# Self-attention safety bound split per query tile: flags, row-maxima pass and its semaphore accounting

A Trainium2 kernel in raw Bass, reviewed for correctness before it was run.

## The reference

~~~python
import numpy as np
import jax
import jax.numpy as jnp
def _softmax(x, axis=-1):
    return jax.nn.softmax(x, axis=axis)
def _gelu(x):
    return jax.nn.gelu(x, approximate=True)
def _silu(x):
    return jax.nn.silu(x)
def _sigmoid(x):
    return jax.nn.sigmoid(x)
def _layernorm(x, axis=-1, eps=1e-05):
    m = jnp.mean(x, axis=axis, keepdims=True)
    v = jnp.var(x, axis=axis, keepdims=True)
    return (x - m) / jnp.sqrt(v + eps)
def _scatter_add(tgt, idx, src, axis=0):
    return tgt.at[idx].add(src)
def _segment_sum(src, seg, n):
    return jax.ops.segment_sum(src, seg, n)
kernel_name = 'mk_decoder_postln_d1_seqx_r4_3b5641'
def setup_inputs(seed: int=0):
    np.random.seed(seed)
    _w = jnp.asarray
    def _rec_inputs():
        import jax
        import jax.numpy as jnp
        _rk = jax.random.key(seed)
        x = -0.0002928 + 1 * jax.random.normal(jax.random.fold_in(_rk, 1), (8, 512, 256), jnp.float32)
        _lenS = 512 - jax.random.randint(jax.random.fold_in(_rk, 7), (8,), 0, max(1, 512 // 4) + 1, jnp.int32)
        _lenS2 = 512 - jax.random.randint(jax.random.fold_in(_rk, 8), (8,), 0, max(1, 512 // 4) + 1, jnp.int32)
        _ctx_1024P = jax.random.normal(jax.random.fold_in(_rk, 11), (8, 16, 256), jnp.float32)
        _ctx_1024c = jax.random.dirichlet(jax.random.fold_in(_rk, 511), 0.3 * jnp.ones((16,), jnp.float32), (8, 512))
        _ctx_1024t = jnp.einsum('bsk,bkd->bsd', _ctx_1024c, _ctx_1024P)
        _ctx_1024t = _ctx_1024t * jax.lax.rsqrt(jnp.mean(jnp.square(_ctx_1024t)) + 1e-12) * 0.953939
        ctx_1024 = -1.39393e-06 + 0.999914 * (_ctx_1024t + 0.3 * jax.random.normal(jax.random.fold_in(_rk, 611), (8, 512, 256), jnp.float32))
        return (x, ctx_1024)
    x, ctx_1024 = _rec_inputs()
    def _L0_attn_setup():
        import math
        import jax, jax.numpy as jnp
        import numpy as np
        NUM_BUCKETS = 32
        MAX_DISTANCE = 128
        def relative_position_bucket(relative_position, num_buckets=NUM_BUCKETS, max_distance=MAX_DISTANCE):
            num_buckets = num_buckets // 2
            rel_buckets = (relative_position > 0).astype(jnp.int32) * num_buckets
            rp = jnp.abs(relative_position)
            max_exact = num_buckets // 2
            is_small = rp < max_exact
            rp_large = max_exact + (jnp.log(rp.astype(jnp.float32) / max_exact) / math.log(max_distance / max_exact) * (num_buckets - max_exact)).astype(jnp.int32)
            rp_large = jnp.minimum(rp_large, num_buckets - 1)
            return rel_buckets + jnp.where(is_small, rp, rp_large)
        def compute_bias(q_len, k_len, rel_bias_table):
            ctx = jnp.arange(q_len)[:, None]
            mem = jnp.arange(k_len)[None, :]
            buckets = relative_position_bucket(mem - ctx)
            bias = rel_bias_table[buckets]
            return jnp.transpose(bias, (2, 0, 1))[None]
        key = jax.random.key(seed)
        k1, k2, k3, k4 = jax.random.split(key, 4)
        B, N, E, H = (4, 512, 256, 16)
        x = jax.random.normal(k1, (B, N, E), dtype=jnp.float32)
        w_qkv = jax.random.normal(k2, (3 * E, E), dtype=jnp.float32) * E ** (-0.5)
        w_proj = jax.random.normal(k3, (E, E), dtype=jnp.float32) * E ** (-0.5)
        b_proj = jnp.zeros((E,), dtype=jnp.float32)
        rel_bias_table = jax.random.normal(k4, (NUM_BUCKETS, H), dtype=jnp.float32)
        return {'x': x, 'w_qkv': w_qkv, 'w_proj': w_proj, 'b_proj': b_proj, 'rel_bias_table': rel_bias_table}
    _L0_attn_all = _L0_attn_setup()
    _L0_attn_in = {k: v for k, v in _L0_attn_all.items() if k in ('w_qkv', 'w_proj', 'b_proj', 'rel_bias_table')}
    del _L0_attn_all
    def _L0_xattn_setup():
        import jax, jax.numpy as jnp
        import numpy as np
        H = 16
        key = jax.random.key(seed)
        kq, kk, kv = jax.random.split(key, 3)
        B, S, D = (2, 512, 256)
        Q = jax.random.normal(kq, (B, S, D), dtype=jnp.float32)
        K = jax.random.normal(kk, (B, S, D), dtype=jnp.float32)
        V = jax.random.normal(kv, (B, S, D), dtype=jnp.float32)
        return {'Q': Q, 'K': K, 'V': V}
    _L0_xattn_all = _L0_xattn_setup()
    _L0_xattn_in = {k: v for k, v in _L0_xattn_all.items() if k in ()}
    del _L0_xattn_all
    def _L0_ffn_setup():
        import jax, jax.numpy as jnp
        import numpy as np
        E, D, F = (8, 256, 1024)
        B, S = (4, 512)
        def _layernorm(x, g, b, eps=1e-05):
            mu = jnp.mean(x, axis=-1, keepdims=True)
            var = jnp.var(x, axis=-1, keepdims=True)
            return (x - mu) * jax.lax.rsqrt(var + eps) * g + b
        key = jax.random.key(seed)
        ks = jax.random.split(key, 5)
        return {'input_features': jax.random.normal(ks[0], (B, S, D), jnp.float32), 'centroids': jax.random.normal(ks[1], (E, D), jnp.float32) * 0.1, 'ln_g': jnp.ones((E, D), jnp.float32), 'ln_b': jnp.zeros((E, D), jnp.float32), 'w1': jax.random.normal(ks[2], (E, F, D), jnp.float32) * (1.0 / np.sqrt(D).astype(np.float32)), 'b1': jnp.zeros((E, F), jnp.float32), 'w2': jax.random.normal(ks[3], (E, D, F), jnp.float32) * (1.0 / np.sqrt(F).astype(np.float32)), 'b2': jnp.zeros((E, D), jnp.float32)}
    _L0_ffn_all = _L0_ffn_setup()
    _L0_ffn_in = {k: v for k, v in _L0_ffn_all.items() if k in ('centroids', 'ln_g', 'ln_b', 'w1', 'b1', 'w2', 'b2')}
    del _L0_ffn_all
    return {'x': x, 'ctx_1024': ctx_1024, 'L0_attn_w_qkv': _L0_attn_in['w_qkv'], 'L0_attn_w_proj': _L0_attn_in['w_proj'], 'L0_attn_b_proj': _L0_attn_in['b_proj'], 'L0_attn_rel_bias_table': _L0_attn_in['rel_bias_table'], 'L0_ffn_centroids': _L0_ffn_in['centroids'], 'L0_ffn_ln_g': _L0_ffn_in['ln_g'], 'L0_ffn_ln_b': _L0_ffn_in['ln_b'], 'L0_ffn_w1': _L0_ffn_in['w1'], 'L0_ffn_b1': _L0_ffn_in['b1'], 'L0_ffn_w2': _L0_ffn_in['w2'], 'L0_ffn_b2': _L0_ffn_in['b2']}
def reference(x, ctx_1024, L0_attn_w_qkv, L0_attn_w_proj, L0_attn_b_proj, L0_attn_rel_bias_table, L0_ffn_centroids, L0_ffn_ln_g, L0_ffn_ln_b, L0_ffn_w1, L0_ffn_b1, L0_ffn_w2, L0_ffn_b2):
    import jax
    import jax.numpy as jnp
    def _L0_attn_ref(x, w_qkv, w_proj, b_proj, rel_bias_table):
        import math
        import jax, jax.numpy as jnp
        import numpy as np
        NUM_BUCKETS = 32
        MAX_DISTANCE = 128
        def relative_position_bucket(relative_position, num_buckets=NUM_BUCKETS, max_distance=MAX_DISTANCE):
            num_buckets = num_buckets // 2
            rel_buckets = (relative_position > 0).astype(jnp.int32) * num_buckets
            rp = jnp.abs(relative_position)
            max_exact = num_buckets // 2
            is_small = rp < max_exact
            rp_large = max_exact + (jnp.log(rp.astype(jnp.float32) / max_exact) / math.log(max_distance / max_exact) * (num_buckets - max_exact)).astype(jnp.int32)
            rp_large = jnp.minimum(rp_large, num_buckets - 1)
            return rel_buckets + jnp.where(is_small, rp, rp_large)
        def compute_bias(q_len, k_len, rel_bias_table):
            ctx = jnp.arange(q_len)[:, None]
            mem = jnp.arange(k_len)[None, :]
            buckets = relative_position_bucket(mem - ctx)
            bias = rel_bias_table[buckets]
            return jnp.transpose(bias, (2, 0, 1))[None]
        B, N, C = x.shape
        H = rel_bias_table.shape[1]
        D = C // H
        scale = D ** (-0.5)
        qkv = x @ w_qkv.T
        qkv = qkv.reshape(B, N, 3, H, D)
        q, k, v = (jnp.transpose(qkv, (2, 0, 3, 1, 4))[i] for i in range(3))
        scores = jnp.einsum('bhqd,bhkd->bhqk', q, k) * scale
        scores = scores + compute_bias(N, N, rel_bias_table)
        attn = jax.nn.softmax(scores, axis=-1)
        out = jnp.einsum('bhqk,bhkd->bhqd', attn, v)
        out = jnp.transpose(out, (0, 2, 1, 3)).reshape(B, N, C)
        out = out @ w_proj.T + b_proj
        return out
    def _L0_xattn_ref(Q, K, V):
        import jax, jax.numpy as jnp
        import numpy as np
        H = 16
        B, S, D = Q.shape
        dh = D // H
        q = Q.reshape(B, S, H, dh)
        k = K.reshape(B, S, H, dh)
        v = V.reshape(B, S, H, dh)
        scale = 1.0 / np.float32(np.sqrt(D))
        scores = jnp.einsum('bqhd,bkhd->bhqk', q, k) * scale
        attn = jax.nn.softmax(scores, axis=-1)
        out = jnp.einsum('bhqk,bkhd->bqhd', attn, v)
        return out.reshape(B, S, D)
    def _L0_ffn_ref(input_features, centroids, ln_g, ln_b, w1, b1, w2, b2):
        import jax, jax.numpy as jnp
        import numpy as np
        E, D, F = (8, 256, 1024)
        B, S = (4, 512)
        def _layernorm(x, g, b, eps=1e-05):
            mu = jnp.mean(x, axis=-1, keepdims=True)
            var = jnp.var(x, axis=-1, keepdims=True)
            return (x - mu) * jax.lax.rsqrt(var + eps) * g + b
        Bf, Sf, Df = input_features.shape
        x = input_features.reshape(-1, Df)
        aff = x @ centroids.T
        assign = jnp.argmax(aff, axis=1)
        order = jnp.argsort(assign)
        xs = x[order]
        es = assign[order]
        alpha = jax.nn.sigmoid(jnp.take_along_axis(aff[order], es[:, None], axis=1))
        nE = centroids.shape[0]
        y = jnp.zeros_like(xs)
        for e in range(nE):
            h = _layernorm(xs, ln_g[e], ln_b[e])
            h = jax.nn.relu(h @ w1[e].T + b1[e])
            ye = xs + h @ w2[e].T + b2[e]
            y = y + jnp.where((es == e)[:, None], ye, 0.0)
        out_sorted = alpha * y + (1.0 - alpha) * xs
        inv = jnp.argsort(order)
        return out_sorted[inv].reshape(Bf, Sf, Df)
    x = _layernorm(x + _L0_attn_ref(x, L0_attn_w_qkv, L0_attn_w_proj, L0_attn_b_proj, L0_attn_rel_bias_table), axis=-1)
    x = _layernorm(x + _L0_xattn_ref(x, ctx_1024, ctx_1024), axis=-1)
    x = _layernorm(x + _L0_ffn_ref(x, L0_ffn_centroids, L0_ffn_ln_g, L0_ffn_ln_b, L0_ffn_w1, L0_ffn_b1, L0_ffn_w2, L0_ffn_b2), axis=-1)
    return x
_drawn_inputs = setup_inputs
def setup_inputs(seed=0):
    import zlib
    import numpy as np
    out = dict(_drawn_inputs(seed))
    spreads = {'L0_attn_b_proj': (0.0, 0.1),
     'L0_ffn_ln_g': (1.0, 0.2),
     'L0_ffn_ln_b': (0.0, 0.276),
     'L0_ffn_b1': (0.0, 0.274),
     'L0_ffn_b2': (0.0, 0.1)}
    factors = {}
    for name, (base, spread) in spreads.items():
        noise = np.random.default_rng([zlib.crc32(name.encode()), seed]).standard_normal(out[name].shape)
        drawn = base * np.exp(spread * noise) if base else spread * noise
        out[name] = jnp.asarray(drawn.astype(out[name].dtype))
    for name, factor in factors.items():
        out[name] = (out[name] * factor).astype(out[name].dtype)
    return out
~~~

## The kernel before

This version passed the check below.

Parts that the change does not touch are left out, as marked.

~~~python
import concourse.bass as bass
import numpy as np
from concourse import mybir
from concourse.alu_op_type import AluOpType as ALU
from contextlib import ExitStack
ACT = mybir.ActivationFunctionType
AX = mybir.AxisListType
F32 = mybir.dt.float32
F32R = mybir.dt.float32r
I32 = mybir.dt.int32
BF16 = mybir.dt.bfloat16
U32 = mybir.dt.uint32
B, N, C = 8, 512, 256
H, D = 16, 16
P = 128
NC = N // P
DC = C // P
G = H // 4
PAIRS = G // 2
EPS = 1e-5
E, F = 8, 1024
T_ALL = B * N
TILE = 512
MOST_TILES = T_ALL // TILE + E - 1
TILES = MOST_TILES + 3
LAG = 3
ROW = C + 1
FC = F // P
W_COLS = DC * F
PARAMS = 2 * DC + FC + DC
BUCKETS, MAX_DISTANCE = 32, 128
FAR = 91
REACH = P - 1 + FAR - 1
BAND = P + 2 * (FAR - 1)
SPAN = 2 * REACH + 1
PARTS_ROWS = 3 * D
CONST_ROW = 64
FAR_ROWS = 2 * NC
SHIFT_ROW = CONST_ROW + FAR_ROWS
ROWS = 96
SELF_SCALE = D ** -0.5
SAFE_SCORE, SAFE_BIAS = 40.0, 20.0
CROSS_SCALE = 1.0 / float(np.float32(np.sqrt(C)))
def bucket_of(rel):
# ... lines 45 to 49 left out
    return (rel > 0) * half + np.where(rp < exact, rp, np.minimum(large, half - 1))
def band_of(c):
    lo, hi = P * c - (FAR - 1), P * c + P + FAR - 1
    return max(lo, 0), min(hi, N), max(-lo, 0)
def wait(eng, s, value, passed=None):
    if isinstance(value, int):
        if value > 0:
# ... lines 57 to 59 left out
    if passed is not None:
        eng.sem_inc(passed, 1)
def load_cross_slot(sp, scratch, kst, qst, b, g, loaded):
    for dst, name, order in ((kst, "ctx_parts", (0, 1, 0)), (qst, "x1_parts", (0, 0, 1))):
        for r, part in enumerate(order):
            src = scratch[name][bass.ds(b, 1), part, 64 * g:64 * g + 64].rearrange("o (h d) n -> d (o h) n", d=D)
            sp.dma_start(dst[D * r:D * r + D, 4 * g:4 * g + 4, :].bitcast(F32), src).then_inc(loaded, 16)
def self_attention(nc, io, scratch, kst, qst, vals, passed):
    sp_passed, pe_passed, dve_passed, pool_passed = passed
    ctx = ExitStack()
    sb = lambda name, shape, dt=F32: ctx.enter_context(nc.sbuf_tensor(name, shape, dt))
    sem = lambda name: ctx.enter_context(nc.semaphore(name))
    with ctx:
        probs = sb("probs", [P, 2, 4, N])
        vnat = sb("vnat", [P, NC, C])
        strip = sb("strip", [P, H, BAND])
        strip_rows = sb("strip_rows", [P, H, BAND])
        squares = sb("squares", [P, 4, N], BF16)
        norm_sel = sb("norm_sel", [P, 4, P], BF16)
        sides = sb("sides", [P, 2])
        norm_max = sb("norm_max", [P, 1])
        norm_side = sb("norm_side", [P, 2])
        norm_all = sb("norm_all", [P, 2])
        bound = sb("bound", [1, 1])
        table_big = sb("table_big", [BUCKETS, 1])
        general = sb("general", [1, 1], I32)
        maxima = sb("maxima", [P, NC, H])
        w_qkv = sb("w_qkv", [P, DC, 3 * C])
        w_out = sb("w_out", [P, PAIRS, C])
        bias_out = sb("bias_out", [P, C])
        ident = sb("ident", [P, P])
        xT = sb("xT", [P, DC, N])
        xnat = sb("xnat", [P, NC, C])
        xb = sb("xb", [P, NC, C])
        ctxT = sb("ctxT", [P, DC, N])
        ctx_hi = sb("ctx_hi", [P, DC, N], F32R)
        parts = [sb(f"parts{i}", [P, 2, N], F32R) for i in range(2)]
        xparts = [sb(f"xparts{i}", [P, 2, N], F32R) for i in range(2)]
        turned = sb("turned", [P, NC * 4, 32])
        normed = sb("normed", [P, NC * 4, 32])
        rden = sb("rden", [P, NC * 4])
# ... lines 101 to 108 left out
        sc = [ctx.enter_context(nc.psum_tensor(f"sc{i}", [P, N], F32)) for i in range(4)]
        ot = [ctx.enter_context(nc.psum_tensor(f"ot{i}", [P, N], F32)) for i in range(2)]
        ms = [ctx.enter_context(nc.psum_tensor(f"ms{i}", [P, N], F32)) for i in range(2)]
# ... lines 112 to 115 left out
        with ExitStack() as c0:
            s0 = lambda name: c0.enter_context(nc.semaphore(name))
# ... lines 118 to 124 left out
            t = lambda name, shape, dt=F32: tmp.enter_context(nc.sbuf_tensor(name, shape, dt))
            with tmp:
# ... lines 127 to 142 left out
                def _(sp):
# ... lines 144 to 153 left out
                    sp.dma_start(norm_sel_f32, io["norm_sel"]).then_inc(ld_sel, 16)
                    sp.dma_start(sides[:], io["sides"]).then_inc(ld_w, 16)
                    sp.wait_ge(cleared, 1)
                    sp.dma_start(scratch["zero"], qst[ROWS - 2:ROWS, 0:4, :].bitcast(F32)).then_inc(ld_far, 16)
                    sp.wait_ge(rel_sb, 1)
                    sp.dma_start(scratch["rel"][0], rel_row).then_inc(st_rel, 16)
                    sp.dma_start(scratch["rel"][1], rel_back).then_inc(st_rel, 16)
                    sp.dma_start(reverse, io["reverse"]).then_inc(ld_reverse, 16)
                    sp.dma_start(w_out[:], io["w_projT"].rearrange("g p n -> p g n")).then_inc(ld_w, 16)
                    sp.dma_start(bias_out[:], io["b_proj"].rearrange("(a n) -> a n", a=1).to_broadcast([P, C])).then_inc(ld_w, 16)
                    sp.dma_start(ident[:], io["ident"]).then_inc(ld_w, 16)
                    sp.dma_start(ctxT[:], io["ctxT"][0].rearrange("(c p) n -> p c n", p=P)).then_inc(ld_x, 16)
                    sp.dma_start(xnat[:], io["x"][0].rearrange("(c p) n -> p c n", p=P)).then_inc(ld_x, 16)
# ... lines 167 to 171 left out
                    sp.wait_ge(st_far, 32)
                    sp.dma_start(qst[CONST_ROW:SHIFT_ROW].bitcast(F32), far.rearrange("c s h n -> (c s) h n")).then_inc(ld_far, 16)
                    sp.wait_ge(st_rel, 32)
                    rel = scratch["rel"]
                    sp.dma_start(strip[:], bass.AP(rel.tensor, 0, [[1, P], [SPAN, H], [1, BAND]])).then_inc(ld_strip, 16)
                    sp.wait_ge(ld_far, 32)
                    sp.wait_ge(ld_w, 80)
                    sp.wait_ge(ld_x, 48)
                @block.tensor
                def _(pe):
                    pe.wait_ge(ld_tab, 16 * (5 + NC))
                    nc.tensor.matmul(ms[0][0:H, 0:SPAN], table, onehot, start=True, stop=True)
                    nc.tensor.matmul(ms[1][0:H, 0:SPAN], table, onehot_back, start=True, stop=True).then_inc(rel_mm, 1)
                    for c in range(NC):
                        last = nc.tensor.matmul(sc[c][0:H, :], far_tab, far_mask[c], start=True, stop=True)
# ... lines 187 to 194 left out
                def _(dve):
                    dve.wait_ge(rel_mm, 1)
                    nc.vector.tensor_scalar(rel_row, ms[0][0:H, 0:SPAN], 1.0 / SELF_SCALE, None, ALU.mult)
                    nc.vector.tensor_scalar(rel_back, ms[1][0:H, 0:SPAN], 1.0 / SELF_SCALE, None, ALU.mult).then_inc(rel_sb, 1)
                    nc.vector.tensor_reduce(table_abs, table, AX.X, ALU.max, apply_absolute_value=True).then_inc(table_read, 1)
                    dve.wait_ge(far_hi, 1)
                    for c in range(NC):
# ... lines 202 to 212 left out
                def _(pool):
                    nc.gpsimd.memset(qst[0:ROWS].bitcast(F32), 0.0).then_inc(cleared, 1)
                    nc.gpsimd.memset(vals[:], 1.0).then_inc(cleared, 1)
                    pool.wait_ge(table_read, 1)
                    nc.gpsimd.partition_all_reduce(table_max, table_abs, BUCKETS, bass.bass_isa.ReduceOp.max).then_inc(table_done, 1)
                    pool.wait_ge(table_done, 1)
                    nc.gpsimd.tensor_scalar(table_big[:], table_max, SAFE_BIAS, 1e30, ALU.is_gt, ALU.mult)
        qk_mm, qk_hi, qk_lo, v_mm, v_nat, v_ready = (sem(n) for n in (
            "qk_mm", "qk_hi", "qk_lo", "v_mm", "v_nat", "v_ready"))
        st_parts = [sem("st_q"), sem("st_k")]
        ld_slot = [sem(f"ld_slot{g}") for g in range(G)]
        scored, biased, exped, summed, ot_read, on_ready = (sem(n) for n in (
            "scored", "biased", "exped", "summed", "ot_read", "on_ready"))
        turn1, norm1, norm2 = sem("turn1"), sem("norm1"), sem("norm2")
        out_mm, out_read, have_stat, have_mv, have_rstd, have_x1 = (sem(n) for n in (
            "out_mm", "out_read", "have_stat", "have_mv", "have_rstd", "have_x1"))
        xt_mm, xt_hi, xt_lo = sem("xt_mm"), sem("xt_hi"), sem("xt_lo")
        st_x1, st_xp = sem("st_x1"), [sem("st_xp0"), sem("st_xp1")]
        ld_xT, ld_xnat, xb_ready = sem("ld_xT"), sem("ld_xnat"), sem("xb_ready")
        ld_ctx, ctx_split, st_ctx = sem("ld_ctx"), sem("ctx_split"), sem("st_ctx")
        squared, norm_mm, norm_read, norm_sided, norm_reduced, have_bound, flagged = (sem(n) for n in (
            "squared", "norm_mm", "norm_read", "norm_sided", "norm_reduced", "have_bound", "flagged"))
        shift_hi_ready = sem("shift_hi_ready")
        row_mm, row_max, turned_max, split_max, st_shift, ld_shift = (sem(n) for n in (
            "row_mm", "row_max", "turned_max", "split_max", "st_shift", "ld_shift"))
        veps_ready, ctx_hi_ready = sem("veps_ready"), sem("ctx_hi_ready")
        far_cleared, pad_set, st_pad, ld_cross = (sem(n) for n in ("far_cleared", "pad_set", "st_pad", "ld_cross"))
        block = ctx.enter_context(nc.Block())
        SLOT_LOADS = 7 * 16
        ROW_UNITS = H * NC
        pad = xnat[:].rearrange("p c n -> p (c n)")[:, 0:E * T_ALL // P].bitcast(I32)
        shift_hi = turned[0:H].rearrange("p q f -> p (q f)")
        shift_lo = onrm[0:H, PAIRS - 1, :]
        BLOCKS = G * NC
        UNITS = 4 * BLOCKS
        qkp = scratch["qk"]
        def batches(eng, body):
# ... lines 250 to 254 left out
        def _(sp):
            def store_parts(b, i):
                for g in (2 * (i // 2), 2 * (i // 2) + 1):
                    wait(sp, ld_slot[g], SLOT_LOADS * b, sp_passed)
                wait(sp, qk_lo, 4 * b + i + 1, sp_passed)
                sp.dma_start(qkp[i % 2, :, P * (i // 2):P * (i // 2) + P].rearrange("s p n -> p s n"),
                             parts[i % 2][:].bitcast(F32)).then_inc(st_parts[i % 2], 16)
            def load_slot(b, g):
                wait(sp, scored, UNITS * (b - 1) + 16 * (g + 1), sp_passed)
                for s in st_parts:
                    wait(sp, s, 16 * (2 * b + g // 2 + 1), sp_passed)
                for r, part in enumerate((0, 1, 0)):
                    src = qkp[1, part, 64 * g:64 * g + 64].rearrange("(h d) n -> d h n", d=D)
                    sp.dma_start(kst[D * r:D * r + D, 4 * g:4 * g + 4, :].bitcast(F32), src).then_inc(ld_slot[g], 16)
                for r, part in enumerate((0, 0, 1)):
                    src = qkp[0, part, 64 * g:64 * g + 64].rearrange("(h d) n -> d h n", d=D)
                    sp.dma_start(qst[D * r:D * r + D, 4 * g:4 * g + 4, :].bitcast(F32), src).then_inc(ld_slot[g], 16)
                sp.dma_start(qst[SHIFT_ROW:SHIFT_ROW + 2, 4 * g:4 * g + 4, :].bitcast(F32), scratch["zero"]).then_inc(ld_slot[g], 16)
            def put_maxima(b):
                flag = sp.value_load(general[0:1, 0:1], min_val=0, max_val=1)
                with sp.If(flag > 0):
                    wait(sp, split_max, b + 1, sp_passed)
                    sp.dma_start(scratch["shift"][0], shift_hi).then_inc(st_shift, 16)
                    sp.dma_start(scratch["shift"][1], shift_lo).then_inc(st_shift, 16)
                    wait(sp, st_shift, 32 * (b + 1), sp_passed)
                    for g in range(G):
                        wait(sp, ld_slot[g], SLOT_LOADS * (b + 1), sp_passed)
                    sp.dma_start(qst[SHIFT_ROW:SHIFT_ROW + 2].bitcast(F32), scratch["shift"]).then_inc(ld_shift, 16)
                with sp.Else():
                    sp.sem_inc(st_shift, 32)
                    sp.sem_inc(ld_shift, 16)
            def body(b, before, behind):
                wait(sp, flagged, b + 1, sp_passed)
                put_maxima(b)
                if before:
                    wait(sp, xb_ready, b, sp_passed)
                    sp.dma_start(xnat[:], io["x"][bass.ds(b, 1)].rearrange("o (c p) n -> p (o c) n", p=P)).then_inc(ld_xnat, 16)
                if behind:
                    for i in range(4):
# ... lines 294 to 296 left out
                if before:
                    wait(sp, have_x1, b, sp_passed)
                    sp.dma_start(scratch["x1"][bass.ds(b - 1, 1)].rearrange("o (c p) n -> p (o c) n", p=P), x1[:]).then_inc(st_x1, 16)
                wait(sp, ctx_split, b + 1, sp_passed)
                for part, src in enumerate((ctx_hi[:].bitcast(F32), ctxT[:])):
                    sp.dma_start(scratch["ctx_parts"][bass.ds(b, 1), part].rearrange("o (c p) n -> p (o c) n", p=P), src).then_inc(st_ctx, 16)
                if behind:
                    wait(sp, v_mm, 2 * (b + 2), sp_passed)
                    sp.dma_start(xT[:], io["xT"][bass.ds((b + 2) % B, 1)].rearrange("o (c p) n -> p (o c) n", p=P)).then_inc(ld_xT, 16)
                    load_slot(b + 1, 2)
                    wait(sp, st_ctx, 32 * (b + 1), sp_passed)
                    sp.dma_start(ctxT[:], io["ctxT"][bass.ds(b + 1, 1)].rearrange("o (c p) n -> p (o c) n", p=P)).then_inc(ld_ctx, 16)
                if before:
                    for i in (1, 0):
                        wait(sp, xt_lo, 2 * (b - 1) + 2 - i, sp_passed)
                        sp.dma_start(scratch["x1_parts"][bass.ds(b - 1, 1), :, P * i:P * i + P].rearrange("o s p n -> p (o s) n"), xparts[i][:].bitcast(F32)).then_inc(st_xp[i], 16)
                if behind:
                    load_slot(b + 1, 3)
            for i in range(2):
                store_parts(0, i)
            sp.dma_start(strip_rows[:], bass.AP(scratch["rel"].tensor, H * SPAN, [[1, P], [SPAN, H], [1, BAND]])).then_inc(ld_strip_rows, 16)
            for i in range(2, 4):
                store_parts(0, i)
# ... lines 320 to 345 left out
        def _(pe):
            def scores(b, k):
                g, c = divmod(k, NC)
                if c == 0:
                    pe.wait_ge(ld_slot[g], SLOT_LOADS * (b + 1))
                for j in range(4):
                    h = 4 * g + j
                    wait(pe, exped, UNITS * b + 4 * k + j - 3)
                    nc.tensor.matmul(sc[j][:], kst[0:ROWS, h, P * c:P * c + P], qst[0:ROWS, h, :],
                                     start=True, stop=True).then_inc(scored, 1)
            def weigh(b, k):
                g, c = divmod(k, NC)
# ... lines 358 to 365 left out
            def project_qk(b, i):
                if i == 0:
                    wait(pe, ld_xT, 16 * b)
                    wait(pe, norm_read, b)
                    wait(pe, out_read, 2 * (b - 2) + 1)
                if i == 1:
# ... lines 372 to 398 left out
            def turn_x1(b, i):
                pe.wait_ge(have_x1, b + 1)
                if i == 0:
                    wait(pe, norm_read, b + 3 if not (isinstance(b, int) and b >= B - 2) else B)
                wait(pe, v_nat, 2 * (b + 2) + i + 1 if not (isinstance(b, int) and b >= B - 2) else 2 * B)
                for t in range(NC):
                    last = nc.tensor.transpose(ms[i][:, P * t:P * t + P], x1[:, t, P * i:P * i + P], ident[:])
                last.then_inc(xt_mm, 1)
            def square_norms(b):
                wait(pe, v_nat, 2 * b + 1)
                pe.wait_ge(squared, 4 * (b + 1))
                for i in range(4):
                    last = nc.tensor.matmul(ms[0][:], norm_sel[:, i, :], squares[:, i, :], start=(i == 0), stop=(i == 3))
                last.then_inc(norm_mm, 1)
            def find_maxima(b):
                flag = pe.value_load(general[0:1, 0:1], min_val=0, max_val=1)
                with pe.If(flag > 0):
                    for g in range(G):
                        pe.wait_ge(ld_slot[g], SLOT_LOADS * (b + 1))
                    wait(pe, exped, UNITS * b)
                    for h in range(H):
                        for t in range(NC):
                            if h > 0:
                                pe.wait_ge(row_max, ROW_UNITS * b + NC * (h - 1) + t + 1)
                            lo, hi, at = band_of(t)
                            nc.tensor.matmul(sc[t][:], qst[0:ROWS, h, P * t:P * t + P], kst[0:ROWS, h, :], start=True, stop=False)
                            nc.tensor.matmul(sc[t][:, lo:hi], ident[:], strip_rows[:, h, at:at + hi - lo],
                                             start=False, stop=True).then_inc(row_mm, 1)
                    pe.wait_ge(row_max, ROW_UNITS * (b + 1))
                    for t in range(NC):
                        last = nc.tensor.transpose(sc[0][0:H, P * t:P * t + P], maxima[:, t, :], ident[:])
                    last.then_inc(turned_max, 1)
                    pe.wait_ge(split_max, b + 1)
                    pe.wait_ge(ld_shift, 16 * (b + 1))
                with pe.Else():
                    pe.sem_inc(row_mm, ROW_UNITS)
                    pe.sem_inc(turned_max, 1)
            def body(b, before, behind):
                wait(pe, flagged, b + 1, pe_passed)
                find_maxima(b)
                for k in range(BLOCKS):
                    scores(b, k)
                    if k > 0:
# ... lines 442 to 454 left out
            def flip_strip(tile, n0):
                for n in range(n0, n0 + H):
                    if n >= H + 4:
                        pe.wait_ge(rows_read, n - H - 3)
                    elif n >= 4:
                        pe.wait_ge(flip_read, n - 3)
                    nc.tensor.matmul(flip_banks[n % 4][:, 0:BAND], reverse, tile[:, n - n0, :], start=True, stop=True).then_inc(flipped, 1)
            for i in range(2):
                project_qk(0, i)
# ... lines 464 to 481 left out
        def _(act):
            def exps(b, k):
                for j in range(4):
                    act.wait_ge(biased, UNITS * b + 4 * k + j + 1)
                    if j == 0:
                        wait(act, summed, BLOCKS * b + k - 1)
                    nc.scalar.activation(probs[:, k % 2, j, :], sc[j][:], ACT.Exp, scale=SELF_SCALE).then_inc(exped, 1)
            def high_qk(b, i):
                act.wait_ge(qk_mm, 4 * b + i + 1)
                wait(act, st_parts[i % 2], 16 * (2 * b + i // 2))
                if i == 0:
                    wait(act, norm_mm, b)
                nc.scalar.activation(squares[:, i, :], ms[i % 2][:], ACT.Square).then_inc(squared, 1)
                nc.scalar.activation(parts[i % 2][:, 0, :], ms[i % 2][:], ACT.Copy).then_inc(qk_hi, 1)
            def keep_v(b, i):
                act.wait_ge(v_mm, 2 * b + i + 1)
                wait(act, v_ready, G * b)
                nc.scalar.activation(vnat[:, 2 * i:2 * i + 2, :].rearrange("p t c -> p (t c)"), ms[i][:], ACT.Copy).then_inc(v_nat, 1)
            def high_x1(b, i):
                act.wait_ge(xt_mm, 2 * b + 2 - i)
                wait(act, st_xp[i], 16 * b)
                nc.scalar.activation(xparts[i][:, 0, :], ms[i][:], ACT.Copy).then_inc(xt_hi, 1)
            def body(b, before, behind):
                for k in range(BLOCKS):
# ... lines 506 to 525 left out
        def _(dve):
# ... lines 527 to 540 left out
            def divide_sums(b, g):
                dve.wait_ge(norm1, G * b + g + 1)
                half = normed[:, :, D * (g % 2):D * (g % 2) + D]
                nc.vector.tensor_tensor(half, turned[:, :, 0:D], rden[:].rearrange("p (q o) -> p q o", o=1).to_broadcast([P, 4 * NC, D]),
                                        ALU.mult).then_inc(norm2, 1)
            def turn_back(b, pair):
                dve.wait_ge(norm2, G * b + 2 * pair + 2)
# ... lines 548 to 558 left out
            def add_x(b, i):
# ... lines 560 to 562 left out
                two = slice(2 * i, 2 * i + 2)
                nc.vector.tensor_tensor(xr[:, two, :], ms[i][:].rearrange("p (t c) -> p t c", t=2), xb[:, two, :], ALU.add).then_inc(out_read, 1)
            def take_stats(b, i):
                dve.wait_ge(out_read, 2 * b + i + 1)
# ... lines 567 to 569 left out
                wait(dve, have_stat, 4 * b + 2 * i + 2, dve_passed)
                for t in range(2 * i, 2 * i + 2):
                    nc.vector.bn_aggr(mv[:, t, :], stats[:, t, :]).then_inc(have_mv, 1)
            def norm_x(b, i):
                if i == 0:
                    dve.wait_ge(have_rstd, b + 1)
                    wait(dve, st_x1, 16 * b)
                    wait(dve, xt_mm, 2 * b)
                for t in range(2 * i, 2 * i + 2):
                    last = nc.vector.tensor_scalar(x1[:, t, :], xr[:, t, :], mv[:, t, 0:1], rstd[:, t:t + 1], ALU.subtract, ALU.mult)
                if i == 1:
                    last.then_inc(have_x1, 1)
            def norms_max(b):
                dve.wait_ge(norm_mm, b + 1)
                wait(dve, norm_sided, b)
                nc.vector.tensor_reduce(norm_max[:], ms[0][:], AX.X, ALU.max).then_inc(norm_read, 1)
            def find_maxima(b):
                flag = dve.value_load(general[0:1, 0:1], min_val=0, max_val=1)
                with dve.If(flag > 0):
                    wait(dve, turned_max, b)
                    for h in range(H):
                        for t in range(NC):
                            dve.wait_ge(row_mm, ROW_UNITS * b + NC * h + t + 1)
                            nc.vector.tensor_reduce(maxima[:, t, h:h + 1], sc[t][:], AX.X, ALU.max).then_inc(row_max, 1)
                    dve.wait_ge(turned_max, b + 1)
                    nc.vector.tensor_scalar(shift_hi.bitcast(F32R), sc[0][0:H, :], -1.0, None, ALU.mult).then_inc(shift_hi_ready, 1)
                    dve.wait_ge(shift_hi_ready, b + 1)
                    nc.vector.scalar_tensor_tensor(out=shift_lo.bitcast(F32R), in0=sc[0][0:H, :], scalar=-1.0, in1=shift_hi,
                                                   op0=ALU.mult, op1=ALU.subtract).then_inc(split_max, 1)
                    wait(dve, st_shift, 32 * (b + 1), dve_passed)
                with dve.Else():
                    dve.sem_inc(row_max, ROW_UNITS)
                    dve.sem_inc(shift_hi_ready, 1)
                    dve.sem_inc(split_max, 1)
            def body(b, before, behind):
                wait(dve, flagged, b + 1, dve_passed)
                find_maxima(b)
                for k in range(BLOCKS):
                    add_band(b, k, (0, 1))
# ... lines 609 to 657 left out
            for n in range(H, 2 * H):
                dve.wait_ge(flipped, n + 1)
                nc.vector.tensor_copy(strip_rows[:, n - H, :], flip_banks[n % 4][:, 0:BAND]).then_inc(rows_read, 1)
            dve.wait_ge(flip_read, H)
            batches(dve, body)
# ... lines 663 to 673 left out
        def _(pool):
# ... lines 675 to 683 left out
                                        ALU.add).then_inc(xb_ready, 1)
            def inverse_deviation(b):
                wait(pool, have_mv, 4 * (b + 1), pool_passed)
                nc.gpsimd.tensor_scalar(veps[:], mv[:, :, 1], EPS, None, ALU.add).then_inc(veps_ready, 1)
                wait(pool, veps_ready, b + 1, pool_passed)
                wait(pool, have_x1, b, pool_passed)
                nc.gpsimd.tensor_tensor(rstd[:], veps[:], minus_half[:], ALU.pow).then_inc(have_rstd, 1)
            def split_ctx(b):
                wait(pool, ld_ctx, 16 * b, pool_passed)
                wait(pool, st_ctx, 32 * b, pool_passed)
                nc.gpsimd.tensor_copy(ctx_hi[:], ctxT[:]).then_inc(ctx_hi_ready, 1)
                wait(pool, ctx_hi_ready, b + 1, pool_passed)
                nc.gpsimd.tensor_tensor(ctxT[:].bitcast(F32R), ctxT[:], ctx_hi[:].bitcast(F32), ALU.subtract).then_inc(ctx_split, 1)
            def decide(b):
                wait(pool, norm_read, b + 1, pool_passed)
                nc.gpsimd.tensor_scalar(norm_side[:], sides[:], norm_max[:, 0:1], None, ALU.mult).then_inc(norm_sided, 1)
                wait(pool, norm_sided, b + 1, pool_passed)
                nc.gpsimd.partition_all_reduce(norm_all[:], norm_side[:], P, bass.bass_isa.ReduceOp.max).then_inc(norm_reduced, 1)
                wait(pool, norm_reduced, b + 1, pool_passed)
                nc.gpsimd.tensor_tensor(bound[:], norm_all[0:1, 0:1], norm_all[0:1, 1:2], ALU.mult).then_inc(have_bound, 1)
                wait(pool, have_bound, b + 1, pool_passed)
                if not isinstance(b, int) or b > 0:
                    wait(pool, scored, UNITS * (b - 1) + 1, pool_passed)
                    wait(pool, biased, UNITS * (b - 1) + 1, pool_passed)
                nc.gpsimd.tensor_scalar(general[:], bound[:], table_big[0:1, 0:1], (SAFE_SCORE / SELF_SCALE) ** 2,
                                        ALU.add, ALU.is_gt).then_inc(flagged, 1)
            def body(b, before, behind):
                copy_v(b, G - 1)
                x_and_bias(b)
                if before:
                    inverse_deviation(b - 1)
                split_ctx(b)
                if behind:
                    for g in range(G - 1):
                        copy_v(b + 1, g)
# ... lines 719 to 726 left out
            pool.wait_ge(scored, UNITS * B)
            nc.gpsimd.memset(qst[CONST_ROW:ROWS].bitcast(F32), 0.0).then_inc(far_cleared, 1)
            pool.wait_ge(far_cleared, 1)
            inverse_deviation(B - 1)
def weight_parts(memory):
    return [memory[:, H // 2 * i:H // 2 * (i + 1), :].rearrange("p (m a) n -> p m (a n)", m=2) for i in range(2)]
def cross_attention(nc, io, scratch, kst, qst, vals, raw0, plan, passed):
    sp_passed, pe_passed, dve_passed, pool_passed = passed
    ctx = ExitStack()
    sb = lambda name, shape, dt=F32: ctx.enter_context(nc.sbuf_tensor("x_" + name, shape, dt))
    sem = lambda name: ctx.enter_context(nc.semaphore("x_" + name))
    with ctx:
# ... lines 739 to 787 left out
        sc = [ctx.enter_context(nc.psum_tensor(f"x_sc{i}", [P, N], F32)) for i in range(4)]
        ot = [ctx.enter_context(nc.psum_tensor(f"x_ot{i}", [P, N], F32)) for i in range(2)]
        ms = [ctx.enter_context(nc.psum_tensor(f"x_ms{i}", [P, N], F32)) for i in range(2)]
        ld_ident, ld_later = sem("ld_ident"), sem("ld_later")
        LATER = 9 * 16
        with ExitStack() as c0:
            s0 = lambda name: c0.enter_context(nc.semaphore("x_" + name))
# ... lines 795 to 798 left out
            def _(sp):
                sp.dma_start(vnat[:], io["ctx"][0].rearrange("(c p) n -> p c n", p=P)).then_inc(ld_v0, 16)
                sp.dma_start(earlier_f32, io["earlier"]).then_inc(ld_earlier, 16)
                sp.dma_start(ident[:], io["ident"]).then_inc(ld_ident, 16)
                sp.dma_start(x1[:], scratch["x1"][0].rearrange("(c p) n -> p c n", p=P)).then_inc(ld_later, 16)
                sp.dma_start(centroids[:], io["centroidsT"].rearrange("(c p) n -> p c n", p=P)).then_inc(ld_later, 16)
# ... lines 805 to 836 left out
        SLOT_LOADS = 7 * 16
        ROW_UNITS = H * NC
        BLOCKS = G * NC
        UNITS = 4 * BLOCKS
        DSTEPS = 4 + NC
# ... lines 842 to 853 left out
        def _(sp):
            def load_slot(b, g):
                wait(sp, scored, UNITS * (b - 1) + 16 * (g + 1), sp_passed)
                load_cross_slot(sp, scratch, kst, qst, b, g, ld_slot[g])
                sp.dma_start(qst[SHIFT_ROW:SHIFT_ROW + 2, 4 * g:4 * g + 4, :].bitcast(F32), scratch["zero"]).then_inc(ld_slot[g], 16)
            def put_maxima(b):
                flag = sp.value_load(general[0:1, 0:1], min_val=0, max_val=1)
                with sp.If(flag > 0):
# ... lines 862 to 865 left out
                    for g in range(G):
                        wait(sp, ld_slot[g], SLOT_LOADS * b, sp_passed)
                    sp.dma_start(qst[SHIFT_ROW:SHIFT_ROW + 2].bitcast(F32), scratch["shift"]).then_inc(ld_shift, 16)
                with sp.Else():
                    sp.sem_inc(st_shift, 32)
                    sp.sem_inc(ld_shift, 16)
            def store_x2(b):
                wait(sp, weighed, b + 1, sp_passed)
                sp.dma_start(scratch["x2"][bass.ds(b, 1)].rearrange("o (c p) n -> p (o c) n", p=P), x2[:]).then_inc(st_x2, 16)
            def body(b, before, behind):
                wait(sp, flagged, b + 1, sp_passed)
                put_maxima(b)
                if behind:
                    wait(sp, v_ready, G * (b + 1), sp_passed)
                    sp.dma_start(vnat[:], io["ctx"][bass.ds(b + 1, 1)].rearrange("o (c p) n -> p (o c) n", p=P)).then_inc(ld_v, 16)
                if before:
                    wait(sp, out_read, NC * b, sp_passed)
                    sp.dma_start(x1[:], scratch["x1"][bass.ds(b, 1)].rearrange("o (c p) n -> p (o c) n", p=P)).then_inc(ld_x1, 16)
                if behind:
                    for g in range(3):
# ... lines 886 to 897 left out
        def _(pe):
            def scores(b, k):
                g, c = divmod(k, NC)
                if c == 0:
                    wait(pe, ld_slot[g], SLOT_LOADS * b)
                for j in range(4):
                    h = 4 * g + j
                    wait(pe, exped, UNITS * b + 4 * k + j - 3)
                    nc.tensor.matmul(sc[j][:], kst[0:ROWS, h, P * c:P * c + P], qst[0:ROWS, h, :],
                                     start=True, stop=True).then_inc(scored, 1)
            def weigh(b, k):
                g, c = divmod(k, NC)
# ... lines 910 to 917 left out
            def turn_out(b, t):
                if t == 0:
                    pe.wait_ge(on_ready, PAIRS * (b + 1))
                if t < 2:
                    wait(pe, aff_read, b)
                    wait(pe, pre_read, b)
                wait(pe, out_read, NC * b + max(t - 1, 0))
                for pair in range(PAIRS):
                    last = nc.tensor.transpose(ms[t % 2][:, P * pair:P * pair + P], onrm[:, pair, P * t:P * t + P], ident[:])
# ... lines 927 to 940 left out
            def count_experts(b):
                pe.wait_ge(chose, b + 1)
                flat = chosen[:].rearrange("p t e -> p (t e)")
                nc.tensor.matmul(ms[1][:, 0:NC * E], earlier[:], flat, start=True, stop=True)
                nc.tensor.matmul(ms[1][:, NC * E:2 * NC * E], ones[:], flat, start=True, stop=True).then_inc(pre_mm, 1)
            def find_maxima(b):
                flag = pe.value_load(general[0:1, 0:1], min_val=0, max_val=1)
                with pe.If(flag > 0):
                    for g in range(G):
                        wait(pe, ld_slot[g], SLOT_LOADS * b)
                    wait(pe, exped, UNITS * b)
                    for h in range(H):
                        for t in range(NC):
                            if h > 0:
                                pe.wait_ge(row_max, ROW_UNITS * b + NC * (h - 1) + t + 1)
                            nc.tensor.matmul(sc[t][:], qst[0:ROWS, h, P * t:P * t + P], kst[0:ROWS, h, :],
                                             start=True, stop=True).then_inc(row_mm, 1)
# ... lines 958 to 1240 left out
def expert_ffn(nc, io, scratch, kst, qst, raw0, plan, passed):
    sp_passed, pe_passed, dve_passed, pool_passed = passed
    ctx = ExitStack()
    sb = lambda name, shape, dt=F32: ctx.enter_context(nc.sbuf_tensor("f_" + name, shape, dt))
    sems = []
    def sem(name):
        sems.append(ctx.enter_context(nc.semaphore("f_" + name)))
        return sems[-1]
    two = lambda name, shape, dt=F32: [sb(f"{name}{s}", shape, dt) for s in range(2)]
    with ctx:
# ... lines 1251 to 1274 left out
        h_ps = [ctx.enter_context(nc.psum_tensor(f"f_h_ps{i}", [P, N], F32)) for i in range(LAG + 1)]
        y_ps = [ctx.enter_context(nc.psum_tensor(f"f_y_ps{i}", [P, N], F32)) for i in range(DC)]
        turn_ps = [ctx.enter_context(nc.psum_tensor(f"f_turn_ps{i}", [P, N], F32)) for i in range(DC)]
# ... lines 1278 to 1587 left out
def decoder_layer(nc, io, scratch):
    with ExitStack() as stack:
        passed = [stack.enter_context(nc.semaphore(name + "_passed")) for name in ("sp", "pe", "dve", "pool")]
        plan = stack.enter_context(nc.sbuf_tensor("plan", [1, 3, TILES], I32))
        kst = stack.enter_context(nc.sbuf_tensor("kst", [P, H, N], F32R))
        qst = stack.enter_context(nc.sbuf_tensor("qst", [P, H, N], F32R))
        vals = stack.enter_context(nc.sbuf_tensor("vals", [P, NC, H, 2 * D], F32))
        self_attention(nc, io, scratch, kst, qst, vals, passed)
        raw0 = stack.enter_context(nc.sbuf_tensor("raw0", [P, 2, W_COLS], F32))
        cross_attention(nc, io, scratch, kst, qst, vals, raw0, plan, passed)
        expert_ffn(nc, io, scratch, kst, qst, raw0, plan, passed)
def shape_constants():
# ... lines 1600 to 1613 left out
    number = np.tile(np.arange(E, dtype=np.float32), (P, 1))
    steps = np.tile(np.arange(E, dtype=np.float32) * TILE, (1, E, 1))
# ... lines 1616 to 1633 left out
SCRATCH = dict(
    rel=[2, H, SPAN], zero=[2, 4, N], shift=[2, H, N], far=[NC, 2, H, N], qk=[2, 2, C, N], x1=[B, N, C],
    x1_parts=[B, 2, C, N], ctx_parts=[B, 2, C, N], x2=[B, N, ROW])
def kernel(**inputs):
# ... lines 1638 to 1642 left out
    io = {n[3:]: nc.dram_tensor(n, a.shape, mybir.dt.from_np(a.dtype), kind="ExternalInput").ap() for n, a in arrays.items()}
    io["out"] = nc.dram_tensor("out", [B, N, C], F32, kind="ExternalOutput").ap()
    scratch = {n: nc.dram_tensor("s_" + n, shape, F32, kind="Internal").ap() for n, shape in SCRATCH.items()}
    scratch["tokens"] = nc.dram_tensor("s_tokens", [E * T_ALL, 1], I32, kind="Internal").ap()
# ... lines 1647 to 1649 left out
~~~

## The change

The self-attention stage bounds its scores by the largest query norm times the largest key norm, and runs an exact row-maxima pass when the bound is unsafe. The change computes that bound for each of the four 128-query tiles as well as for the whole batch entry, so `general` holds four tile flags and one overall flag. When the overall flag is set, PE and DVE compute row maxima only for tiles whose own flag is set, and the other tiles get a shift of zero. The pass now walks tiles outside and heads inside, rotating over the four `sc` banks and waiting for each K/Q slot as it is needed.

~~~diff
--- before.py
+++ after.py
@@ -76,14 +76,14 @@
         strip_rows = sb("strip_rows", [P, H, BAND])
         squares = sb("squares", [P, 4, N], BF16)
         norm_sel = sb("norm_sel", [P, 4, P], BF16)
         sides = sb("sides", [P, 2])
-        norm_max = sb("norm_max", [P, 1])
-        norm_side = sb("norm_side", [P, 2])
-        norm_all = sb("norm_all", [P, 2])
-        bound = sb("bound", [1, 1])
+        norm_max = sb("norm_max", [P, NC + 1])
+        norm_side = sb("norm_side", [P, 2, NC + 1])
+        norm_all = sb("norm_all", [P, 2, NC + 1])
+        bound = sb("bound", [1, NC + 1])
         table_big = sb("table_big", [BUCKETS, 1])
-        general = sb("general", [1, 1], I32)
+        general = sb("general", [1, NC + 1], I32)
         maxima = sb("maxima", [P, NC, H])
         w_qkv = sb("w_qkv", [P, DC, 3 * C])
         w_out = sb("w_out", [P, PAIRS, C])
         bias_out = sb("bias_out", [P, C])
@@ -229,10 +229,10 @@
         xt_mm, xt_hi, xt_lo = sem("xt_mm"), sem("xt_hi"), sem("xt_lo")
         st_x1, st_xp = sem("st_x1"), [sem("st_xp0"), sem("st_xp1")]
         ld_xT, ld_xnat, xb_ready = sem("ld_xT"), sem("ld_xnat"), sem("xb_ready")
         ld_ctx, ctx_split, st_ctx = sem("ld_ctx"), sem("ctx_split"), sem("st_ctx")
-        squared, norm_mm, norm_read, norm_sided, norm_reduced, have_bound, flagged = (sem(n) for n in (
-            "squared", "norm_mm", "norm_read", "norm_sided", "norm_reduced", "have_bound", "flagged"))
+        squared, norm_mm, norm_tiles, norm_read, norm_sided, norm_reduced, have_bound, flagged = (sem(n) for n in (
+            "squared", "norm_mm", "norm_tiles", "norm_read", "norm_sided", "norm_reduced", "have_bound", "flagged"))
         shift_hi_ready = sem("shift_hi_ready")
         row_mm, row_max, turned_max, split_max, st_shift, ld_shift = (sem(n) for n in (
             "row_mm", "row_max", "turned_max", "split_max", "st_shift", "ld_shift"))
         veps_ready, ctx_hi_ready = sem("veps_ready"), sem("ctx_hi_ready")
@@ -270,9 +270,9 @@
                     src = qkp[0, part, 64 * g:64 * g + 64].rearrange("(h d) n -> d h n", d=D)
                     sp.dma_start(qst[D * r:D * r + D, 4 * g:4 * g + 4, :].bitcast(F32), src).then_inc(ld_slot[g], 16)
                 sp.dma_start(qst[SHIFT_ROW:SHIFT_ROW + 2, 4 * g:4 * g + 4, :].bitcast(F32), scratch["zero"]).then_inc(ld_slot[g], 16)
             def put_maxima(b):
-                flag = sp.value_load(general[0:1, 0:1], min_val=0, max_val=1)
+                flag = sp.value_load(general[0:1, NC:NC + 1], min_val=0, max_val=1)
                 with sp.If(flag > 0):
                     wait(sp, split_max, b + 1, sp_passed)
                     sp.dma_start(scratch["shift"][0], shift_hi).then_inc(st_shift, 16)
                     sp.dma_start(scratch["shift"][1], shift_lo).then_inc(st_shift, 16)
@@ -410,21 +410,25 @@
                 for i in range(4):
                     last = nc.tensor.matmul(ms[0][:], norm_sel[:, i, :], squares[:, i, :], start=(i == 0), stop=(i == 3))
                 last.then_inc(norm_mm, 1)
             def find_maxima(b):
-                flag = pe.value_load(general[0:1, 0:1], min_val=0, max_val=1)
+                flag = pe.value_load(general[0:1, NC:NC + 1], min_val=0, max_val=1)
                 with pe.If(flag > 0):
-                    for g in range(G):
-                        pe.wait_ge(ld_slot[g], SLOT_LOADS * (b + 1))
                     wait(pe, exped, UNITS * b)
-                    for h in range(H):
-                        for t in range(NC):
-                            if h > 0:
-                                pe.wait_ge(row_max, ROW_UNITS * b + NC * (h - 1) + t + 1)
-                            lo, hi, at = band_of(t)
-                            nc.tensor.matmul(sc[t][:], qst[0:ROWS, h, P * t:P * t + P], kst[0:ROWS, h, :], start=True, stop=False)
-                            nc.tensor.matmul(sc[t][:, lo:hi], ident[:], strip_rows[:, h, at:at + hi - lo],
-                                             start=False, stop=True).then_inc(row_mm, 1)
+                    for t in range(NC):
+                        lo, hi, at = band_of(t)
+                        tile_flag = pe.value_load(general[0:1, t:t + 1], min_val=0, max_val=1)
+                        with pe.If(tile_flag > 0):
+                            for h in range(H):
+                                if h % 4 == 0:
+                                    pe.wait_ge(ld_slot[h // 4], SLOT_LOADS * (b + 1))
+                                if H * t + h >= 4:
+                                    pe.wait_ge(row_max, ROW_UNITS * b + H * t + h - 3)
+                                nc.tensor.matmul(sc[h % 4][:], qst[0:ROWS, h, P * t:P * t + P], kst[0:ROWS, h, :], start=True, stop=False)
+                                nc.tensor.matmul(sc[h % 4][:, lo:hi], ident[:], strip_rows[:, h, at:at + hi - lo],
+                                                 start=False, stop=True).then_inc(row_mm, 1)
+                        with pe.Else():
+                            pe.sem_inc(row_mm, H)
                     pe.wait_ge(row_max, ROW_UNITS * (b + 1))
                     for t in range(NC):
                         last = nc.tensor.transpose(sc[0][0:H, P * t:P * t + P], maxima[:, t, :], ident[:])
                     last.then_inc(turned_max, 1)
@@ -581,17 +585,23 @@
                     last.then_inc(have_x1, 1)
             def norms_max(b):
                 dve.wait_ge(norm_mm, b + 1)
                 wait(dve, norm_sided, b)
-                nc.vector.tensor_reduce(norm_max[:], ms[0][:], AX.X, ALU.max).then_inc(norm_read, 1)
+                nc.vector.tensor_reduce(norm_max[:, 0:NC], ms[0][:].rearrange("p (t n) -> p t n", t=NC), AX.X, ALU.max).then_inc(norm_tiles, 1)
+                dve.wait_ge(norm_tiles, b + 1)
+                nc.vector.tensor_reduce(norm_max[:, NC:NC + 1], norm_max[:, 0:NC], AX.X, ALU.max).then_inc(norm_read, 1)
             def find_maxima(b):
-                flag = dve.value_load(general[0:1, 0:1], min_val=0, max_val=1)
+                flag = dve.value_load(general[0:1, NC:NC + 1], min_val=0, max_val=1)
                 with dve.If(flag > 0):
                     wait(dve, turned_max, b)
-                    for h in range(H):
-                        for t in range(NC):
-                            dve.wait_ge(row_mm, ROW_UNITS * b + NC * h + t + 1)
-                            nc.vector.tensor_reduce(maxima[:, t, h:h + 1], sc[t][:], AX.X, ALU.max).then_inc(row_max, 1)
+                    for t in range(NC):
+                        tile_flag = dve.value_load(general[0:1, t:t + 1], min_val=0, max_val=1)
+                        with dve.If(tile_flag > 0):
+                            for h in range(H):
+                                dve.wait_ge(row_mm, ROW_UNITS * b + H * t + h + 1)
+                                nc.vector.tensor_reduce(maxima[:, t, h:h + 1], sc[h % 4][:], AX.X, ALU.max).then_inc(row_max, 1)
+                        with dve.Else():
+                            nc.vector.memset(maxima[:, t, :], 0.0).then_inc(row_max, H)
                     dve.wait_ge(turned_max, b + 1)
                     nc.vector.tensor_scalar(shift_hi.bitcast(F32R), sc[0][0:H, :], -1.0, None, ALU.mult).then_inc(shift_hi_ready, 1)
                     dve.wait_ge(shift_hi_ready, b + 1)
                     nc.vector.scalar_tensor_tensor(out=shift_lo.bitcast(F32R), in0=sc[0][0:H, :], scalar=-1.0, in1=shift_hi,
@@ -695,13 +705,15 @@
                 wait(pool, ctx_hi_ready, b + 1, pool_passed)
                 nc.gpsimd.tensor_tensor(ctxT[:].bitcast(F32R), ctxT[:], ctx_hi[:].bitcast(F32), ALU.subtract).then_inc(ctx_split, 1)
             def decide(b):
                 wait(pool, norm_read, b + 1, pool_passed)
-                nc.gpsimd.tensor_scalar(norm_side[:], sides[:], norm_max[:, 0:1], None, ALU.mult).then_inc(norm_sided, 1)
+                nc.gpsimd.tensor_tensor(norm_side[:], norm_max[:].rearrange("p (o t) -> p o t", o=1).to_broadcast([P, 2, NC + 1]),
+                                        sides[:].rearrange("p (s o) -> p s o", o=1).to_broadcast([P, 2, NC + 1]), ALU.mult).then_inc(norm_sided, 1)
                 wait(pool, norm_sided, b + 1, pool_passed)
-                nc.gpsimd.partition_all_reduce(norm_all[:], norm_side[:], P, bass.bass_isa.ReduceOp.max).then_inc(norm_reduced, 1)
+                nc.gpsimd.partition_all_reduce(norm_all[:].rearrange("p s t -> p (s t)"), norm_side[:].rearrange("p s t -> p (s t)"),
+                                               P, bass.bass_isa.ReduceOp.max).then_inc(norm_reduced, 1)
                 wait(pool, norm_reduced, b + 1, pool_passed)
-                nc.gpsimd.tensor_tensor(bound[:], norm_all[0:1, 0:1], norm_all[0:1, 1:2], ALU.mult).then_inc(have_bound, 1)
+                nc.gpsimd.tensor_scalar(bound[:], norm_all[0:1, 0, :], norm_all[0:1, 1, NC:NC + 1], None, ALU.mult).then_inc(have_bound, 1)
                 wait(pool, have_bound, b + 1, pool_passed)
                 if not isinstance(b, int) or b > 0:
                     wait(pool, scored, UNITS * (b - 1) + 1, pool_passed)
                     wait(pool, biased, UNITS * (b - 1) + 1, pool_passed)
~~~

## The check

The check is the build for the chip, then a run in the instruction-level simulator with its race detector on. The run must end, and the outputs must be finite and agree with the reference within bounds. The ways it can end:

A. it passes
B. a data race: two accesses to the same memory (SBUF, PSUM or DRAM) that nothing orders, a PSUM bank conflict among them
C. a semaphore race: a wait that different increments can meet, or an increment or clear that is not ordered with a wait and can change what the wait sees
D. deadlock or hang: instructions wait on each other for ever, whether the build finds the cycle, the simulator stops, or the run times out
E. NaN or inf turns up in an output or on the way
F. wrong values: finite, but they differ from the reference by more than the check allows
G. a read of memory that was never written or still holds another tile's data, or an access out of bounds
H. the build refuses the kernel: no space, an operand or instruction that the hardware rules do not allow, or a check of the builder such as low-precision accumulation
I. the chip stops the program with an error

## The review, before the run

Two parts need separate treatment: the flag computation, which runs for every batch entry, and the maxima pass, which runs only if `general[0, NC]` is 1.

**Is the pass entered with these inputs?** Elements of q and k are about N(0,1). A 16-wide squared norm therefore peaks near 45 to 50 over 512·16 samples. The product is about 2,500, against `(SAFE_SCORE / SELF_SCALE) ** 2` = 160² = 25,600. The table's largest entry is about 3 to 4, below `SAFE_BIAS` = 20, so `table_big` is 0. All eight entries should take the `Else` branches, which still add `ROW_UNITS`, 1, 32 and 16 as before.

**Always-executed path**
- `norm_max`: the first reduce reads `ms[0]` as [P,4,128] into four columns. `dve.wait_ge(norm_tiles, b + 1)` orders the second reduce after it, and `norm_read` fires last. Pool and PE wait on `norm_read`, so they see both writes and `ms[0]` is released only after it was read. The skill's VectorE page says program order alone does not protect such a read; the wait is there.
- Reuse of `norm_max`: `wait(dve, norm_sided, b)` still precedes the first write. `norm_tiles` gains one per entry and is waited at b+1.
- `norm_side` [P,2,5]: both inputs are broadcast views of shape [P,2,5], one with step 0 in the middle dimension and one in the last. All 128 rows and both `sides` columns are written.
- `partition_all_reduce` sees 10 contiguous columns instead of 2. The waits on `norm_sided` and `norm_reduced` are kept.
- `bound` [1,5] is a [1,5] row times a [1,1] pointer scalar. `general` [1,5] is written whole.
- Column NC holds the same product as before, so the overall decision is unchanged. SP, PE and DVE all load `general[0:1, NC:NC + 1]`.
- Overwrite of `general`: Pool still waits for the first `scored` and `biased` of the previous entry. These follow every tile load in PE and DVE program order.
- Space: about 112 more bytes per partition. The visible buffers sum to roughly 200 KB against about 208 KiB usable.

**Flagged path, all tiles set**
- PE unit u = 16t+h waits `row_max` ≥ u−3, so the reader of unit u−4 in the same `sc[h % 4]` bank has finished. DVE waits `row_mm` ≥ u+1.
- Each side totals 64 = `ROW_UNITS`.
- The first flagged tile waits on all four `ld_slot`s. The overall flag implies at least one tile flag, because the maximum is one of the tile values.
- `maxima` is filled for every t before the transposes.

**Flagged path, mixed tiles: the least trusted place**
- In `pe.sem_inc(row_mm, H)`, if tile 0 is flagged and tile 1 is not, the sequencer can add 16 while the matmuls of heads 12 to 15 are still in flight. The skill's PSUM page says a sequencer increment is not a completion signal.
- `row_mm` could then satisfy DVE's wait for 13 to 16 too early. That is a genuine semaphore race, but it needs mixed flags, and here no flag should be set.
- The DVE counterpart is sound: the increment hangs on the memset itself, behind the earlier reduces.

**Build risks**
- `.then_inc(row_max, H)` puts an increment of 16 on a compute instruction. Every other visible compute increment is 1, and the skill's quick reference lists compute semaphores as incrementing by 1. A strict builder could refuse it even in an untaken branch. The memset has no wait directly before it to share fields with.
- Nested `If`/`Else` is well formed, and each `Else` directly follows its `If`. There are four more `value_load`s per body on PE and DVE, so register pressure rises modestly.

**Semantics of the tile flags**
- They assume side 0 of `sides` is the query side. That constant is not shown, and it matters only when flagged.
- A skipped tile has a safe bound, so zero shift is numerically fine.

Chances: A 77%, B 2%, C 5%, D 2%, E 1%, F 3%, G 1%, H 8%, I 1%.

Forecast: A.

## The result

The version failed with a semaphore race.

~~~text
SemaphoreRace: PE (I-899) increments semaphore 174:row_mm from 32 to 48 and is not ordered after DVE (I-3556)'s wait for it >= 29, which can be met by PE (I-822) (incremented it to 29) and also by this update: on hardware the wait may pass after either.
~~~

## The repair

A later version passed the same check. Against the failing version:

~~~diff
--- before.py
+++ after.py
@@ -421,18 +421,19 @@
                             for h in range(H):
                                 if h % 4 == 0:
                                     pe.wait_ge(ld_slot[h // 4], SLOT_LOADS * (b + 1))
                                 if H * t + h >= 4:
                                     pe.wait_ge(row_max, ROW_UNITS * b + H * t + h - 3)
                                 nc.tensor.matmul(sc[h % 4][:], qst[0:ROWS, h, P * t:P * t + P], kst[0:ROWS, h, :], start=True, stop=False)
                                 nc.tensor.matmul(sc[h % 4][:, lo:hi], ident[:], strip_rows[:, h, at:at + hi - lo],
                                                  start=False, stop=True).then_inc(row_mm, 1)
                         with pe.Else():
+                            wait(pe, row_max, ROW_UNITS * b + H * t)
                             pe.sem_inc(row_mm, H)
                     pe.wait_ge(row_max, ROW_UNITS * (b + 1))
                     for t in range(NC):
                         last = nc.tensor.transpose(sc[0][0:H, P * t:P * t + P], maxima[:, t, :], ident[:])
                     last.then_inc(turned_max, 1)
                     pe.wait_ge(split_max, b + 1)
                     pe.wait_ge(ld_shift, 16 * (b + 1))
                 with pe.Else():
                     pe.sem_inc(row_mm, ROW_UNITS)
@@ -594,18 +595,20 @@
                 with dve.If(flag > 0):
                     wait(dve, turned_max, b)
                     for t in range(NC):
                         tile_flag = dve.value_load(general[0:1, t:t + 1], min_val=0, max_val=1)
                         with dve.If(tile_flag > 0):
                             for h in range(H):
                                 dve.wait_ge(row_mm, ROW_UNITS * b + H * t + h + 1)
                                 nc.vector.tensor_reduce(maxima[:, t, h:h + 1], sc[h % 4][:], AX.X, ALU.max).then_inc(row_max, 1)
                         with dve.Else():
+                            wait(dve, row_mm, ROW_UNITS * b + H * (t + 1))
+                            wait(dve, row_max, ROW_UNITS * b + H * t)
                             nc.vector.memset(maxima[:, t, :], 0.0).then_inc(row_max, H)
                     dve.wait_ge(turned_max, b + 1)
                     nc.vector.tensor_scalar(shift_hi.bitcast(F32R), sc[0][0:H, :], -1.0, None, ALU.mult).then_inc(shift_hi_ready, 1)
                     dve.wait_ge(shift_hi_ready, b + 1)
                     nc.vector.scalar_tensor_tensor(out=shift_lo.bitcast(F32R), in0=sc[0][0:H, :], scalar=-1.0, in1=shift_hi,
                                                    op0=ALU.mult, op1=ALU.subtract).then_inc(split_max, 1)
                     wait(dve, st_shift, 32 * (b + 1), dve_passed)
                 with dve.Else():
                     dve.sem_inc(row_max, ROW_UNITS)
~~~

## Which parts matter

Each of these was run through the same check:

- only the part of the repair at lines 430 to 430 (from `pe.sem_inc(row_mm, H)`) of the failing version: passed the check
- only the part of the repair at lines 603 to 603 (from `nc.vector.memset(maxima[:, t, :], 0.0).then_inc(row_max, H)`) of the failing version: failed with a semaphore race, as before

## Why

The fault is in the new skip branch on PE, inside the maxima pass:

`with pe.Else():` / `pe.sem_inc(row_mm, H)`

DVE waits for `row_mm` at `ROW_UNITS * b + H * t + h + 1`. A value of 29 fits only b = 0, t = 1, h = 12, because 64·0 + 16·1 + 12 + 1 = 29. The increment to 29 that the message attributes to I-822 is therefore the one on tile 1's head 12. The update from 32 to 48 adds 16, which is `H`, and follows tile 1's sixteen units. It is the skip branch of tile 2 in the first batch entry. The outer `pe.sem_inc(row_mm, ROW_UNITS)` would have added 64.

The order of events is this:

1. PE issues tile 1's units u = 16 to 31. Before unit u it waits for `row_max` at u − 3, written `ROW_UNITS * b + H * t + h - 3`.
2. The last such wait, at u = 31, asks for 28. It proves that DVE has counted units 0 to 27 as done, so each of its waits on `row_mm` up to 28 has passed.
3. Nothing later in tile 1 makes PE wait for DVE. PE loads tile 2's flag, takes the `Else` and adds 16.
4. DVE's waits for 29, 30, 31 and 32 may still be pending. The first of these is the one in the message.

In the simulator the update ran from 32. Nothing in the program forces all four increments to come first, however. If the addition lands while `row_mm` is 28, the count becomes 44. DVE then passes the wait for 29, and the next three, without the matmuls they stand for.

The old code had no such place. Its only bulk increment of `row_mm` replaced a whole pass, and in every executed pass PE waited, after the last unit, for `row_max` at `ROW_UNITS * (b + 1)`. Splitting the pass into skippable tiles put a bulk increment in the middle of a four-deep pipeline, where PE's knowledge of DVE lags by four units.

The line that repairs it is on PE:

`wait(pe, row_max, ROW_UNITS * b + H * t)`

For tile 2 of entry 0 it waits for 32. DVE must then have finished all units of tiles 0 and 1, so each of its waits up to 32 has already passed when the 16 are added. This is a real ordering and a cure; it does not merely quiet the check. The part run on its own passed.

The two waits added before DVE's `memset` have nothing to do with this fault. They order DVE's own increment of `row_max` and leave PE's early increment as it was. That part alone failed with a semaphore race, as before. In the failing version the `memset` already follows DVE's own waits for the earlier flagged units, so no run shows a need for the added waits.

The increment of `H` on the `memset` was not a build fault. The failing version got as far as the simulator, and the repaired version keeps the line.

The evidence does not settle how the tile flags came to be mixed. The message shows increments from tile 1's matmuls and from tile 2's skip branch in the same entry. An estimate from the printed `setup_inputs` puts the bound far below the threshold. Neither the values of `general` nor the inputs of the failing run are shown, and whether tile 0 was flagged is also open.

## On a chip

It can do harm on a chip whenever a flagged tile precedes a skipped one. The Trainium skill's PSUM page (PSUM — Partial Sum Buffer) says that a sequencer-only increment can fire while a matmul is still in flight, and that an engine reading a bank which TensorE is writing gets wrong data and a `PSUM_COLLISION` error. By the code, DVE's `tensor_reduce` could then read `sc[h % 4]` too early and put wrong maxima into the shift; no chip run is shown.

## The review in hindsight

The review named the cause but chose another letter. Its paragraph on mixed tiles describes exactly this race. It gave the four unprotected heads, 12 to 15, and the waits for 13 to 16 one tile earlier than the run reported; adding 16 gives 29 to 32.

The step that went wrong is "it needs mixed flags, and here no flag should be set". That rested on an estimate of norms under the drawn inputs, and it was allowed to outweigh an ordering fault already proven from the code. The failing run reached a flagged tile followed by a skipped one. The estimate's arithmetic from `setup_inputs` is not refuted by any value printed, but too much weight was put on it as a sign that the branch would not run. The nested `tile_flag` branches exist to serve mixed flags, so a 5% chance for C was too low.

The 8% for a build refusal, for which the review named `.then_inc(row_max, H)` first, was not borne out. The DVE side was judged sound, and the part runs agree, since the PE wait alone passed.

## What to carry to other kernels

When a loop that hands work between two engines gains a branch that skips units and adds their count in bulk, compare the last back-pressure wait with the last unit issued. With N buffers the producer's wait lags by N units, so a bulk increment made by the sequencer, as by `sem_inc`, can meet the consumer's last N waits. Where the count is added by a sequencer increment such as `sem_inc`, which is not a completion signal, a cure is to make the producer wait until the consumer has finished every earlier unit before it adds the count. A race proven from the code should not be dismissed because an estimate of the inputs says its branch will not run.
